# A change to a kernel

A Trainium2 kernel in raw Bass. Each change is traced through the code before it is run; then its result is given, and at the end why.

## The inputs

From the reference program:

~~~python
kernel_name = 'mk_macaron_d1_jaxref_r8_e076c8'
~~~

The reference program's inputs, by name, type and shape:

~~~text
L0_attn_hidden_states: float32 [8, 256, 256]
L0_attn_Wq: float32 [256, 192]
L0_attn_Wk: float32 [256, 192]
L0_attn_Wv: float32 [256, 384]
L0_attn_Wa: float32 [256, 6]
L0_attn_Wb: float32 [256, 6]
L0_attn_Wg: float32 [256, 384]
L0_attn_Wo: float32 [384, 256]
L0_attn_conv_wq: float32 [192, 4]
L0_attn_conv_wk: float32 [192, 4]
L0_attn_conv_wv: float32 [384, 4]
L0_attn_A_log: float32 [6]
L0_attn_dt_bias: float32 [6]
L0_attn_norm_weight: float32 [64]
L0_ffn_gate_w: float32 [8, 256]
L0_ffn_w1: float32 [8, 256, 176]
L0_ffn_w2: float32 [8, 176, 256]
L0_ffn_w3: float32 [8, 256, 176]
L0_ffn_sw1: float32 [256, 176]
L0_ffn_sw2: float32 [176, 256]
L0_ffn_sw3: float32 [256, 176]
~~~

## The kernel

This version passes the check below. Parts that the changes do not touch are left out, as marked.

~~~python
from contextlib import ExitStack
import concourse.bass as bass
from concourse import mybir
ALU = mybir.AluOpType
ACT = mybir.ActivationFunctionType
AX_X = mybir.AxisListType.X
F32 = mybir.dt.float32
F32R = mybir.dt.float32r
BF16 = mybir.dt.bfloat16
I32 = mybir.dt.int32
P = 128
B, T, D = 8, 256, 256
CH = 32
# ... lines 14 to 16 left out
NT = NG * NC
KD = D // P
NP = NT // 2
TOK = NT * P
E, HID = 8, 176
NE = E + 1
UP = 2 * HID
HH = HID // 2
# ... lines 25 to 27 left out
H, DK, DV = 6, 32, 64
QK, VD = H * DK, H * DV
FEAT = 2 * QK + VD
FM = FEAT // P
GAB = VD + 2 * H
KO = VD // P
INST = NT * H
IH = INST // 32
SENT = (6, 3, 3)
assert sum(SENT) * 8 == INST
TAPS = 4
PAD = TAPS - 1
EARLY = 2
POOL_ROWS = 3
EPS = 1e-5
GTOK = NC * P
GX = 2 * GTOK // P + E - 1
NX = NG * GX
MAXT = GTOK // P
TOP = 2
XR, YR, GR = 4, 4, 8
XS = 3
ZW = GX * D // 4
FRONT = 12
JOBS = ([("sh", n) for n in range(FRONT)] + [("ex", x) for x in range(NX)]
        + [("sh", n) for n in range(FRONT, NT)])
NJ = len(JOBS)
EXJ = [q for q, (kind, _) in enumerate(JOBS) if kind == "ex"]
FIRST = [EXJ[g * GX] for g in range(NG)]
LAST = [EXJ[g * GX + GX - 1] for g in range(NG)]
POS1 = 4
PAIRS = E // 2
PP = 3
LOWS, LOWV = PP, PAIRS - PP + 1
def of_kind(kind, q):
    return sum(k == kind for k, _ in JOBS[:q + 1])
def used(total, ring, r):
    return (total - r + ring - 1) // ring
def shared_at(n):
    return [i for kind, i in JOBS if kind == "sh"].index(n) + 1
C_ID, C_TRI, C_STR, C_BLK = 0, P, 2 * P, 3 * P
C_INC = 4 * P
C_NST = C_INC + CH
C_TIE = C_NST + CH
C_TWO = C_TIE + E * E
C_ONE = C_TWO + E
C_LT = C_ONE + E
C_UPTO = C_LT + P
C_FULL = C_UPTO + E * E
C_SLOT = C_FULL + MAXT
C_ALL = C_SLOT + GX + 1
def constants(np):
    c = np.zeros((P, C_ALL), np.float32)
    p = np.arange(P)
    same = p[:, None] // CH == p[None, :] // CH
    c[:, C_ID:C_ID + P] = np.eye(P)
# ... lines 84 to 98 left out
def macaron(nc, x, wq, wk, wv, wg, wa, wb, wo, cwq, cwk, cwv, a_log, dt_bias, nw, gate_w,
# ... lines 100 to 103 left out
    def at(name, off, shape, dt=F32):
        n = 4
        for s in shape[1:]:
            n *= s
        assert off + n <= room, (name, off + n, room)
        return nc.alloc_sbuf_tensor_at(name, shape, dt, offset=base + off)
# ... lines 110 to 112 left out
    xres = at("xres", 0, [P, NT, D])
    xhi = at("xhi", 16 * KB, [P, KD, TOK], F32R)
    xlo = at("xlo", 32 * KB, [P, KD, TOK], F32R)
    xres = at("xres", 0, [P, NT, D])
# ... lines 117 to 119 left out
    ident = at("ident", o, [P, C_ALL])
    o += 4 * C_ALL
    stats = at("stats", o, [P, NT, 6])
    o += 4 * NT * 6
    moments = at("moments", o, [P, NT, 2])
    o += 4 * NT * 2
    vareps = at("vareps", o, [P, NT])
    o += 4 * NT
    stdev = at("stdev", o, [P, NT])
    o += 4 * NT
    rstd = at("rstd", o, [P, NT])
    o += 4 * NT
    offset = at("offset", o, [P, NT])
    o += 4 * NT
    cw = at("cw", o, [P, FM, TAPS])
    o += 4 * FM * TAPS
    alog, dtb = at("alog", o, [P, H]), at("dtb", o + 32, [P, H])
    o += 64
    nwt = at("nwt", o, [P, 1])
    o += 32
    gr = at("gr", o, [P, KD, E])
# ... lines 141 to 146 stand in the diff
    FA = XN + 4 * 4 * D
    triu = ident[:, C_TRI:C_TRI + P]
    strict = ident[:, C_STR:C_STR + P]
    blocks = ident[:, C_BLK:C_BLK + P]
    incl = ident[:, C_INC:C_INC + CH]
    nstrict = ident[:, C_NST:C_NST + CH]
    tie = ident[:, C_TIE:C_TIE + E * E]
    upto = ident[:, C_UPTO:C_UPTO + E * E].rearrange("p (a b) -> p a b", a=E)
    W13B = 4 * NE * KD * UP
    W2B = 4 * NE * 2 * D
    ffn = []
    for f in range(2):
        t = {}
        t["w13h"] = at(f"w13h_{f}", F, [P, NE, KD, UP], F32R)
        t["w13l"] = at(f"w13l_{f}", F + W13B, [P, NE, KD, UP], F32R)
        t["w2h"] = at(f"w2h_{f}", F + 2 * W13B, [HH, NE, 2, D], F32R)
        t["w2l"] = at(f"w2l_{f}", F + 2 * W13B + W2B, [HH, NE, 2, D], F32R)
        t["r13"] = at(f"r13_{f}", F + W13B if f == 0 else 16 * KB, [P, NE, KD, UP])
        t["r2"] = at(f"r2_{f}", F + 2 * W13B + W2B, [HH, NE, 2, D])
# ... lines 166 to 171 stand in the diff
                                ("less", [P, NG, NC, E], F32), ("m01", [P, NG, NC, TOP, E], F32),
                                ("mt", [P, NG, NC, TOP, E], F32), ("s01", [P, NG, NC, TOP], F32),
                                ("den", [P, NG, NC], F32), ("rden", [P, NG, NC], F32),
                                ("full", [P, NG, E, MAXT], F32), ("tiles", [P, NG, E], F32),
                                ("run", [P, NG, E, E], F32), ("ends", [P, NG, E], F32),
                                ("starts", [P, NG, E], F32), ("posb", [P, NG, NC, E], F32),
                                ("own", [P, NG, GX, E], F32), ("owned", [P, NG, GX], F32),
                                ("owner", [P, NG, 32], I32), ("posi", [P, NG, NC * TOP], I32),
                                ("c01", [P, NG, NC, TOP], F32), ("chosen", [P, NG, NC + 1, E], BF16),
                                ("before_b", [P, P], BF16), ("ones_b", [P, P], BF16)):
            if name == "owner":
                r = (r + 63) // 64 * 64
            t[name] = at(f"{name}_{f}", r, shape, dt)
            n = 2 if dt == BF16 else 4
            for d in shape[1:]:
                n *= d
            if name == "xin" and f == 0:
                zero = at("zero", r, [P, ZW])
                assert 4 * ZW <= 4 * XR * D + 4 * XS * KD * P
            if name == "yg":
                assert n >= 4 * NG * NC * E * E
# ... lines 193 to 199 left out
    wo_r = at("wo_r", o, [P, KO, D])
    AEND = o + 4 * KO * D
# ... lines 202 to 206 left out
    woh = at("woh", o, [P, KO, D], F32R)
    wol = at("wol", o + 4 * KO * D, [P, KO, D], F32R)
    o += 8 * KO * D
# ... lines 210 to 213 left out
    wgabh = at("wgabh", o, [P, KD, GAB], F32R)
    wgabl = at("wgabl", o + 4 * KD * GAB, [P, KD, GAB], F32R)
    o += 8 * KD * GAB
    cb = at("cb", o, [P, 2, B, PAD + T])
    o += 8 * B * (PAD + T)
    YS = o
    ysum0 = at("ysum0", YS, [P, B, T])
    y = at("y", o + 4 * B * T, [P, NG, NC, NQ, CH])
    o += 8 * B * T
    assert o <= FEND, (o, FEND)
    SL = 4 * INST * CH
    assert 12 * KD * FEAT >= SL and 2 * SL <= 8 * KD * (FEAT + GAB) + 4 * B * (PAD + T)
    dec = at("dec", BR, [P, INST, CH])
    kT = at("kT", BR + SL, [P, NT, QK])
    qgT = at("qgT", BR + 2 * SL, [P, NT, QK])
    kb = at("kb", YS, [P, NT // 2, QK])
    tt = at("tt", BR + 3 * SL, [P, INST, CH])
    assert o >= BR + 4 * SL
    ab = at("ab", o, [P, NT, 2 * H])
    o += 4 * NT * 2 * H
# ... lines 234 to 242 stand in the diff
    SB = 4 * NG * VD
    dlt, tmpS, tmpR = (at(n, TL + i * SB, [P, NG, VD]) for i, n in enumerate(["dlt", "tmpS", "tmpR"]))
    osq = tmpR
    assert 4 * IH * 256 <= SB
    tmpU = at("tmpU", TL, [P, IH, 256])
    tmpP = at("tmpP", TL + SB, [P, IH, POOL_ROWS * CH])
    oh = at("oh", TL + 3 * SB, [P, NG, KO, P], F32R)
    ol = at("ol", TL + 4 * SB, [P, NG, KO, P], F32R)
    R = at("R", XN, [P, NG, VD])
    rhsd = at("rhsd", TL, [P, INST, CH])
    ltn = at("ltn", TL, [P, INST, CH])
    sqs = [at("sq0", XN, [P, NT // 2, P]), at("sq1", TL + 4 * TOK, [P, NT // 2, P])]
    ysums = [ysum0, at("ysum1", TL, [P, B, T])] * (FM // 2)
    ysums[FM - 1] = at("ysum5", 40 * KB, [P, B, T])
    o = TL + 5 * SB
    assert o >= TL + SL
    kq = at("kq", 16 * KB, [P, 2, NT, QK])
    X = at("X", 16 * KB, [P, IH, CH, CH])
    U = at("U", 16 * KB + SL, [P, IH, CH, CH])
    S = at("S", 42 * KB, [P, 2, NG, VD])
    ps = ctx.enter_context(nc.psum_tensor("ps", [P, 8, 512], F32))
    sorted_x = [nc.dram_tensor(f"sorted_x{g}", [GX * P, D], F32, kind="Internal").ap() for g in range(NG)]
    sorted_y = [nc.dram_tensor(f"sorted_y{g}", [GX * P, D], F32, kind="Internal").ap() for g in range(NG)]
    tri_out = nc.dram_tensor("tri_out", [NQ, INST, CH, CH], F32, kind="Internal").ap()
    inv_in = nc.dram_tensor("inv_in", [NQ, INST, CH, CH], F32, kind="Internal").ap()
    names = (
        "x_in0 x_in1 const_in rw_sh rw_sd rw_p0 rw_p1 rw_p2 rw_p3 rw_2 rgate rattn small_in x_out0 x_out1 tri_w tri_r inv_w inv_a inv_r "
# ... lines 270 to 276 stand in the diff
        "u_init row_ok inv_ok "
        "r_ok R_ok d_ok dlt_ok o_ok o_ev su_ok S_ok "
        "ost_ok osd_ok on_ok ot_ok oh_ok ol_ok wo_ok wo_ev").split()
    s = {n: sem(n) for n in names + [f"xin{r}" for r in range(XR)] + [f"yst{r}" for r in range(YR)]
         + [f"yg{r}" for r in range(GR)]}
    def gview(r):
        return r.rearrange("p (c b t) -> p c b t", c=TPC, b=NQ)
    def acc3(pe, dst, lh, ll, rh, rl, start, stop, **kw):
        pe.matmul(dst, ll, rh, start=start, stop=False, **kw)
        pe.matmul(dst, lh, rl, start=False, stop=False, **kw)
        return pe.matmul(dst, lh, rh, start=False, stop=stop, **kw)
    block = ctx.enter_context(nc.Block())
    def evicted(f, q):
        if JOBS[q][0] == "ex":
            return s["y_ok"], NX * f + of_kind("ex", q)
        return s["sh_ok"], NT * f + of_kind("sh", q)
    @block.sync
    def _(sp):
        def load_up(f, e0, e1, sm):
            t = ffn[f]
            for k in range(KD):
                r = slice(k * P, (k + 1) * P)
                for w, sw, c in ((w1, sw1, slice(0, HID)), (w3, sw3, slice(HID, UP))):
# ... lines 300 to 304 left out
        def load_shared_down(f, sm):
            for k in range(2):
                sp.dma_start(ffn[f]["r2"][:, E, k, :], sw2[k * HH:(k + 1) * HH, :]).then_inc(s[sm], 16)
        def load_down(f):
            for k in range(2):
                sp.dma_start(ffn[f]["r2"][:, 0:E, k, :],
                             w2[:, k * HH:(k + 1) * HH, :].rearrange("e p d -> p e d")).then_inc(s["rw_2"], 16)
# ... lines 312 to 315 left out
        def clear_sorted(g):
            sp.wait_ge(s["zero_ok"], 1)
            rows = sorted_x[g].rearrange("(p r) d -> p (r d)", p=P)
            for i in range(GX * D // ZW):
                sp.dma_start(rows[:, i * ZW:(i + 1) * ZW], zero[:, :]).then_inc(s[f"zeroed{g}"], 16)
        def sorted_tiles(f):
            def load(i):
# ... lines 323 to 327 left out
                if i >= XR:
                    sp.wait_ge(s["t1_ok"], NX * f + i - XR + 1)
                sp.dma_start(ffn[f]["xin"][:, i % XR, :],
                             sorted_x[g][j * P:(j + 1) * P, :]).then_inc(s[f"xin{i % XR}"], 16)
            def store(i):
                g, j = divmod(i, GX)
                sp.wait_ge(s["y_ok"], NX * f + i + 1)
# ... lines 335 to 341 left out
        sp.dma_start(ident[:, :], consts[:, :]).then_inc(s["const_in"], 16)
# ... lines 343 to 408 left out
        for n in range(0, NT, 2):
            g, c = divmod(n, NC)
            sp.wait_ge(s["cmb_ok"], NT + n + 2)
# ... lines 412 to 417 left out
    def _(pe):
        def layernorm(ph, g):
            if ph == 0 and g == 0:
                pe.wait_ge(s["const_in"], 16)
            for n in range(g * NC, (g + 1) * NC):
# ... lines 423 to 427 left out
                for k in range(KD):
                    mm = pe.transpose(ps[:, m % 4, k * 2 * P + (n % 2) * P:k * 2 * P + (n % 2) * P + P],
                                      xn[:, src, k * P:(k + 1) * P], ident[:, C_ID:C_ID + P])
                mm.then_inc(s["tr_ok"], 1)
        def scores(f, g):
            if g == 0:
                pe.wait_ge(s["wgt_lo"], 1)
            for c in range(NC):
# ... lines 436 to 439 left out
                for k in range(KD):
                    mm = acc3(pe, ps[:, 4 + g, 256 + c * E:256 + (c + 1) * E], xhi[:, k, tok], xlo[:, k, tok],
                              gh[:, k, :], gl[:, k, :], k == 0, k == KD - 1, skip_group_check=True)
            mm.then_inc(s["sc_ok"], 1)
        def positions(f, g):
# ... lines 445 to 451 left out
            for n in range(NC):
                later = NC - n
                mm = pe.matmul(ps[:, 4 + g, 320 + (n + 1) * E:320 + (NC + 1) * E].rearrange("p (n e) -> p n e", e=E),
                               t["ones_b"][:, :], chosen[:, g, n:n + 1, :].broadcast_to((P, later, E)),
                               start=False, stop=(n == NC - 1), skip_group_check=True)
            mm.then_inc(s["pos_ok"], 1)
        def feed_forward(f):
            t = ffn[f]
            expert = {}
            def turn_in(q):
                x_ = JOBS[q][1]
                pe.wait_ge(s[f"xin{x_ % XR}"], 16 * (used(NX, XR, x_ % XR) * f + x_ // XR + 1))
                if x_ >= 2:
                    pe.wait_ge(s["xl_ok"], NX * f + x_ - 1)
                for k in range(KD):
                    mm = pe.transpose(ps[:, 2 + x_ % 2, k * P:(k + 1) * P], t["xin"][:, x_ % XR, k * P:(k + 1) * P],
                                      ident[:, C_ID:C_ID + P])
                mm.then_inc(s["t1_ok"], 1)
            def up(q):
                kind, i = JOBS[q]
                if q == 0:
                    pe.wait_ge(s["wlo_sh"], 2 * f + 1)
                if q in FIRST[:1]:
                    pe.wait_ge(s["wlo_p"], LOWS * f + PP)
                    pe.wait_ge(s["wlo_v"], LOWV * f + PAIRS - PP)
                if q >= 2:
                    pe.wait_ge(s["a_ok"], NJ * f + q - 1)
                dst = ps[:, q % 2, 0:UP]
                if kind == "sh":
                    pe.wait_ge(s["xlo_ok"], NP * 2 * f + i // 2 + 1)
                    tok = slice(i * P, (i + 1) * P)
                    for k in range(KD):
                        mm = acc3(pe, dst, xhi[:, k, tok], xlo[:, k, tok], t["w13h"][:, E, k, :], t["w13l"][:, E, k, :],
                                  k == 0, k == KD - 1)
                else:
                    pe.wait_ge(s["xl_ok"], NX * f + i + 1)
                    e = bass.ds(expert[i], 1)
                    for k in range(KD):
                        mm = acc3(pe, dst, t["xh"][:, i % XS, k, :], t["xl"][:, i % XS, k, :],
                                  t["w13h"][:, e, k, :].rearrange("p o c -> p (o c)"),
# ... lines 492 to 503 stand in the diff
                if q == 0:
                    pe.wait_ge(s["wlo_sh"], 2 * f + 2)
# ... lines 506 to 511 stand in the diff
                dst = ps[:, 6 + q % 2, 0:D]
                for k in range(2):
                    if kind == "sh":
                        wh, wl = t["w2h"][:, E, k, :], t["w2l"][:, E, k, :]
                    else:
                        e = bass.ds(expert[i], 1)
                        wh = t["w2h"][:, e, k, :].rearrange("p o c -> p (o c)")
# ... lines 519 to 525 stand in the diff
                    if q == FIRST[g] - 1:
                        pe.wait_ge(s["owner_ok"], NG * f + g + 1)
                        _, regs = nc.values_load_multi_w_load_instructions(
                            t["owner"][0:1, g, 0:GX], engines=[pe.engine], min_val=0, max_val=E - 1,
                            skip_runtime_bounds_check_because="a count of experts, cut off at the last one on VectorE")
                        expert.update({g * GX + j: v for j, v in enumerate(regs)})
                if q < NJ:
# ... lines 533 to 542 stand in the diff
            job = [0]
            def bank():
                n = job[0]
                job[0] += 1
                if n >= 4:
                    pe.wait_ge(s["pj_ev"], n - 3)
                return n % 4
            def features(m):
                for ch in range(NCHUNK):
                    n = bank()
                    c = slice(ch * CHUNK, (ch + 1) * CHUNK)
                    f = slice(m * P, (m + 1) * P)
                    for k in range(KD):
                        mm = acc3(pe, ps[:, n, :], wqkvh[:, k, f], wqkvl[:, k, f], xhi[:, k, c], xlo[:, k, c],
                                  k == 0, k == KD - 1)
                    mm.then_inc(s["pj_ok"], 1)
            def gate_tiles(r):
                for i in range(4 * r, 4 * r + 4):
                    n = bank()
                    c = slice(i * P, (i + 1) * P)
                    for k in range(KD):
                        mm = acc3(pe, ps[:, n, 0:GAB], xhi[:, k, c], xlo[:, k, c], wgabh[:, k, :], wgabl[:, k, :],
                                  k == 0, k == KD - 1)
                    mm.then_inc(s["pj_ok"], 1)
            def turn(m):
                pe.wait_ge(s["conv_ok"], m + 1)
                for r in range(4):
                    if m > 0:
                        pe.wait_ge(s["tq_ev"], 4 * (m - 1) + r + 1)
                    for i in range(4):
                        g, c = divmod(4 * r + i, NC)
                        mm = pe.transpose(ps[:, 4 + r, i * P:(i + 1) * P],
                                          y[:, g, c, :, :].rearrange("p b t -> p (b t)"),
                                          ident[:, C_ID:C_ID + P])
                    mm.then_inc(s["tq_ok"], 1)
# ... lines 578 to 588 left out
        def decays():
            pe.wait_ge(s["pj_ev"], FM * NCHUNK + NT)
            pe.wait_ge(s["g_ok"], 1)
            gall = small["g"][:, :, :].rearrange("p n h -> p (n h)")
            for r, m in enumerate((triu, strict, blocks)):
                mm = pe.matmul(ps[:, 0, r * INST:(r + 1) * INST], m, gall, start=True, stop=True)
            mm.then_inc(s["cum_ok"], 1)
# ... lines 596 to 604 left out
        def grams(turn):
            pe.wait_ge(s["dec_ok"], INST * CH // 512)
            pe.wait_ge(s["ge_ok"], 1)
            for i in range(INST):
# ... lines 609 to 617 left out
                for q in range(NQ):
                    r = slice(CH * q, CH * q + CH)
                    mm = pe.matmul(ps[r, bank, (i % 8) * 2 * CH:(i % 8 + 1) * 2 * CH], kT[r, n, f], kq[r, :, n, f],
                                   start=True, stop=True)
                if i % 8 == 7:
                    mm.then_inc(s["gm_ok"], 1)
            turn(FM - 1)
        def chunk_steps():
# ... lines 626 to 636 left out
            def predict(c):
                pe.wait_ge(s["S_ok"], c)
                for g, h, r, v in each():
                    mm = pe.matmul(ps[r, g, v], kT[r, g * NC + c, h * DK:(h + 1) * DK], S[r, c % 2, g, v],
                                   start=True, stop=True)
                mm.then_inc(s["r_ok"], 1)
            def within(c):
                for g, h, r, v in each():
                    mm = pe.matmul(ps[r, 4 + g, v], dec[r, (g * NC + c) * H + h, :], dlt[r, g, v],
                                   start=(c == 0 and h == 0), stop=True, skip_group_check=True)
                mm.then_inc(s["o_ok"], 1)
            def turn(c):
                pe.wait_ge(s["on_ok"], c + 1)
                for g in range(NG):
                    if c > 0:
                        pe.wait_ge(s["wo_ev"], NG * (c - 1) + g + 1)
                    for k in range(KO):
                        mm = pe.transpose(ps[:, 6 + g, k * P:(k + 1) * P],
                                          qkv[:, g * NC + c, 2 * QK + k * P:2 * QK + (k + 1) * P],
                                          ident[:, C_ID:C_ID + P])
                    mm.then_inc(s["ot_ok"], 1)
            def deltas(c):
# ... lines 659 to 661 left out
                for g, h, r, v in each():
                    mm = pe.matmul(ps[r, 2 + g, v], tt[r, (g * NC + c) * H + h, :], R[r, g, v],
                                   start=True, stop=True)
                mm.then_inc(s["d_ok"], 1)
# ... lines 666 to 670 left out
            def update(c):
                for g, h, r, v in each():
                    mm = pe.matmul(ps[r, g, v], qkv[r, g * NC + c, QK + h * DK:QK + (h + 1) * DK],
                                   dlt[r, g, v], start=True, stop=True)
                mm.then_inc(s["su_ok"], 1)
            def project_out(c):
                for g in range(NG):
                    pe.wait_ge(s["ol_ok"], NG * c + g + 1)
                    for k in range(KO):
                        mm = acc3(pe, ps[:, 6 + g, 0:D], oh[:, g, k, :], ol[:, g, k, :],
                                  woh[:, k, :], wol[:, k, :], k == 0, k == KO - 1)
                    mm.then_inc(s["wo_ok"], 1)
# ... lines 683 to 715 left out
    def _(act):
        def layernorm(ph, g):
            if g == 0 and ph == 1:
                act.wait_ge(s["moe_ok"], 1)
# ... lines 720 to 737 left out
            for m in range(base // 2, base // 2 + NP // 2):
                act.wait_ge(s["tr_ok"], NT * ph + 2 * m + 2)
                act.copy(xhi[:, :, m * 2 * P:(m + 1) * 2 * P],
# ... lines 741 to 747 left out
        def high_shared_up(f):
            act.wait_ge(s["rw_sh"], 16 * 4 * (f + 1))
            act.copy(ffn[f]["w13h"][:, E, :, :], ffn[f]["r13"][:, E, :, :]).then_inc(s["whi_sh"], 1)
        def high_shared_down(f):
            act.wait_ge(s["rw_sd"], 16 * 2 * (f + 1))
            act.copy(ffn[f]["w2h"][:, E, :, :], ffn[f]["r2"][:, E, :, :]).then_inc(s["whi_sh"], 1)
        def high_pair(f, p):
            act.wait_ge(s[f"rw_p{p}"], 16 * 4 * (f + 1))
            es = slice(2 * p, 2 * p + 2)
            act.copy(ffn[f]["w13h"][:, es, :, :], ffn[f]["r13"][:, es, :, :]).then_inc(s["whi_p"], 1)
        def high_down(f):
            act.wait_ge(s["rw_2"], 32 * (f + 1))
            act.copy(ffn[f]["w2h"][:, 0:E, :, :], ffn[f]["r2"][:, 0:E, :, :]).then_inc(s["whi_2"], 1)
        def feed_forward(f):
            t = ffn[f]
            def silu(q):
                act.wait_ge(s["up_ok"], NJ * f + q + 1)
                if q >= 2:
                    act.wait_ge(s["a_ok"], NJ * f + q - 1)
                act.activation(t["sil"][:, q % 2, :], ps[:, q % 2, 0:HID], ACT.Silu).then_inc(s["silu_ok"], 1)
            def high_in(q):
                i = JOBS[q][1]
                act.wait_ge(s["t1_ok"], NX * f + i + 1)
                if i >= XS:
                    act.wait_ge(s["up_ok"], NJ * f + EXJ[i - XS] + 1)
# ... lines 773 to 778 stand in the diff
                act.copy(t["ah"][:, q % 2, :, :],
                         ps[0:HH, 4 + q % 2, 0:D].rearrange("p (k t) -> p k t", k=2)).then_inc(s["ah_ok"], 1)
            def result(q):
                i = JOBS[q][1]
                act.wait_ge(s["dn_ok"], NJ * f + q + 1)
                uses = used(NX, YR, i % YR) * f + i // YR
# ... lines 785 to 799 stand in the diff
                act.wait_ge(s["cmb_ok"], NT + n + 2)
                for q in range(1, NQ, 2):
                    act.dma_start(out[g * NQ + q, c * CH:(c + 2) * CH].rearrange("(c t) d -> t c d", t=CH),
                                  xres[CH * q:CH * q + CH, n:n + 2, :]).then_inc(s["x_out1"], 16)
        def project():
            act.wait_ge(s["rattn"], 16 * 13)
            act.wait_ge(s["moe_ok"], 1)
            act.copy(wqkvh[:, :, :], wqkv_r[:, :, :]).then_inc(s["attn_hi"], 1)
            act.copy(wgabh[:, :, :], wgab_r[:, :, :]).then_inc(s["attn_hi"], 1)
        def convolve():
            act.wait_ge(s["wo_sc"], 1)
            act.copy(woh[:, :, :], wo_r[:, :, :]).then_inc(s["wo_sc"], 1)
            act.wait_ge(s["small_in"], 16 * 11)
            act.wait_ge(s["cbz"], 1)
            def silu_turned(m):
                for r in range(4):
                    act.wait_ge(s["tq_ok"], 4 * m + r + 1)
                    act.activation(qkv[:, 4 * r:4 * r + 4, m * P:(m + 1) * P],
                                   ps[:, 4 + r, :].rearrange("p (n f) -> p n f", n=4),
                                   ACT.Silu).then_inc(s["tq_ev"], 1)
            job = [0]
            def features(m):
                for ch in range(NCHUNK):
# ... lines 823 to 829 left out
                    act.copy(cb[:, m % 2, g * NQ:(g + 1) * NQ, t0:t0 + TPC * CH].rearrange(
# ... lines 831 to 837 left out
            def gate_tiles(r):
                for i in range(4 * r, 4 * r + 4):
# ... lines 840 to 843 left out
                    act.copy(ab[:, i, :], ps[:, n % 4, VD:GAB]).then_inc(s["pj_ev"], 1)
# ... lines 845 to 852 left out
            def decay_and_beta():
                act.wait_ge(s["z_ok"], 1)
                act.activation(small["ez"][:, :, :], small["az"][:, :, :], ACT.Exp, scale=-1.0).then_inc(s["ez_ok"], 1)
                act.activation(small["eb"][:, :, :], ab[:, :, H:2 * H], ACT.Exp, scale=-1.0).then_inc(s["ez_ok"], 1)
                act.activation(alog[:, :], alog[:, :], ACT.Exp).then_inc(s["ez_ok"], 1)
                act.wait_ge(s["w_ok"], 1)
                act.activation(small["lnw"][:, :, :], small["w"][:, :, :], ACT.Ln).then_inc(s["lnw_ok"], 1)
# ... lines 860 to 883 left out
        def chunk_steps():
            flat = "p n h -> p (n h)"
            def outputs(c):
                act.wait_ge(s["o_ok"], c + 1)
                act.wait_ge(s["R_ok"], c + 1)
                for g in range(NG):
                    e = act.copy(qkv[:, g * NC + c, 2 * QK:FEAT], ps[:, 4 + g, 0:VD])
                e.then_inc(s["o_ev"], 1)
            def high(c):
                for g in range(NG):
                    act.wait_ge(s["ot_ok"], NG * c + g + 1)
                    if c > 0:
                        act.wait_ge(s["wo_ok"], NG * (c - 1) + g + 1)
                    act.copy(oh[:, g, :, :].rearrange("p k t -> p (k t)"),
                             ps[:, 6 + g, 0:KO * P]).then_inc(s["oh_ok"], 1)
            def deltas(c):
                act.wait_ge(s["d_ok"], c + 1)
                act.copy(dlt[:, :, :], ps[:, 2:4, 0:VD]).then_inc(s["dlt_ok"], 1)
            def deviation(c):
                cs = slice(c * NG * H, (c + 1) * NG * H)
                act.wait_ge(s["ost_ok"], c + 1)
                act.activation(small["ostd"][:, :, :].rearrange(flat)[:, cs],
                               small["orms"][:, :, :].rearrange(flat)[:, cs], ACT.Sqrt).then_inc(s["osd_ok"], 1)
            for c in range(NC + 2):
                if 0 < c <= NC:
                    outputs(c - 1)
                if c >= 2:
                    high(c - 2)
                if c < NC:
                    deltas(c)
                if 0 < c <= NC:
# ... lines 915 to 920 stand in the diff
        sigmoid(0, 0)
        high_pair(0, 0)
        high_pair(0, 1)
        high_pair(0, 2)
        layernorm(0, 1)
        sigmoid(0, 1)
        high_pair(0, 3)
        high_down(0)
        feed_forward(0)
        project()
        layernorm(1, 0)
        layernorm(1, 1)
        convolve()
        chunk_steps()
        act.wait_ge(s["ot_ok"], NT)
        act.wait_ge(s["on_ok"], NC)
        high_shared_up(1)
        for p in range(PAIRS):
            high_pair(1, p)
        act.wait_ge(s["wo_ev"], NT)
        high_shared_down(1)
# ... lines 942 to 949 left out
    def _(pool):
        def constants_for_positions(f):
# ... lines 952 to 954 left out
            pool.tensor_copy(t["before_b"][:, :], ident[:, C_LT:C_LT + P]).then_inc(s["init_ok"], 1)
        def low_shared(f):
            t = ffn[f]
            for i, (w, r) in enumerate((("w13", "r13"), ("w2", "r2"))):
                pool.wait_ge(s["whi_sh"], 2 * f + i + 1)
                pool.tensor_tensor(t[w + "l"][:, E, :, :], t[r][:, E, :, :], t[w + "h"][:, E, :, :].bitcast(F32),
                                   ALU.subtract).then_inc(s["wlo_sh"], 1)
        def low_pair(f, p):
            t = ffn[f]
            pool.wait_ge(s["whi_p"], PAIRS * f + p + 1)
            for e in (2 * p, 2 * p + 1):
                ins = pool.tensor_tensor(t["w13l"][:, e, :, :], t["r13"][:, e, :, :], t["w13h"][:, e, :, :].bitcast(F32),
                                         ALU.subtract)
# ... lines 968 to 977 left out
        def gather(f, g):
# ... lines 979 to 981 left out
            for n in range(NC):
                for k in range(TOP):
                    slot = (g * NC + n) * TOP + k
                    if slot >= GR:
                        pool.wait_ge(s["cmb_ok"], NT * f + (slot - GR) // TOP + 1)
# ... lines 987 to 990 left out
        def attention():
            pool.wait_ge(s["moe_ok"], 1)
            pool.memset(cb[:, :, :, 0:PAD], 0.0).then_inc(s["cbz"], 1)
            pool.wait_ge(s["attn_hi"], 2)
            pool.tensor_tensor(wqkvl[:, :, :], wqkv_r[:, :, :], wqkvh[:, :, :].bitcast(F32),
                               ALU.subtract).then_inc(s["attn_lo"], 1)
            pool.tensor_tensor(wgabl[:, :, :], wgab_r[:, :, :], wgabh[:, :, :].bitcast(F32),
                               ALU.subtract).then_inc(s["attn_lo"], 1)
            pool.wait_ge(s["wo_sc"], 2)
            pool.tensor_tensor(wol[:, :, :], wo_r[:, :, :], woh[:, :, :].bitcast(F32),
                               ALU.subtract).then_inc(s["wo_sc"], 1)
# ... lines 1002 to 1004 left out
            gall = small["g"][:, :, :].rearrange("p n h -> p (n h)")
# ... lines 1006 to 1037 left out
            pool.tensor_tensor(vv, vv, small["beta"][:, :, :].unsqueeze(3).broadcast_to((P, NT, H, DV)),
# ... lines 1039 to 1059 left out
        pool.wait_ge(s["const_in"], 16)
        constants_for_positions(0)
        pool.wait_ge(s["wgt_hi"], 1)
        pool.tensor_tensor(gl[:, :, :], gr[:, :, :], gh[:, :, :].bitcast(F32), ALU.subtract).then_inc(s["wgt_lo"], 1)
# ... lines 1064 to 1082 left out
    def _(v):
# ... lines 1084 to 1101 left out
        def layernorm(ph, g):
# ... lines 1103 to 1107 left out
            def normal(n):
                if ph == 1 and n >= 4:
                    v.wait_ge(s["tr_ok"], NT * ph + n - 3)
                v.tensor_scalar(xn[:, n % 4 if ph == 1 else n, :], xres[:, n, :], moments[:, n, 0:1], rstd[:, n:n + 1],
                                ALU.subtract, ALU.mult).then_inc(s["xn_even"], 1)
# ... lines 1113 to 1115 left out
            for m in range(base // 2, base // 2 + NP // 2):
# ... lines 1117 to 1120 left out
                v.tensor_tensor(xlo[:, :, c], ps[:, m % 4, :].rearrange("p (k t) -> p k t", k=KD),
                                xhi[:, :, c].bitcast(F32), ALU.subtract).then_inc(s["xlo_ok"], 1)
        def low_pair(f, p):
# ... lines 1124 to 1126 left out
            v.tensor_tensor(t["w13l"][:, es, :, :], t["r13"][:, es, :, :], t["w13h"][:, es, :, :].bitcast(F32),
                            ALU.subtract).then_inc(s["wlo_v"], 1)
        def low_down(f):
            t = ffn[f]
            v.wait_ge(s["whi_2"], f + 1)
            v.tensor_tensor(t["w2l"][:, 0:E, :, :], t["r2"][:, 0:E, :, :], t["w2h"][:, 0:E, :, :].bitcast(F32),
                            ALU.subtract).then_inc(s["wlo_v"], 1)
        def route(f, g):
# ... lines 1135 to 1138 left out
            pick = ident[:, C_TWO:C_TWO + E].unsqueeze(1).broadcast_to((P, NC, E))
            pick1 = ident[:, C_ONE:C_ONE + E].unsqueeze(1).broadcast_to((P, NC, E))
# ... lines 1141 to 1147 left out
            link(v.tensor_tensor(rank, rank, less, ALU.subtract))
# ... lines 1149 to 1151 left out
            link(v.tensor_tensor(m01[:, :, 1, :], mt[:, :, 0, :], m01[:, :, 0, :], ALU.subtract))
# ... lines 1153 to 1159 left out
                                        op0=ALU.mult, op1=ALU.mult))
            v.wait_ge(s["pos_ok"], NG * f + g + 1)
            rows = ps[:, 4 + g, 320:320 + NC * E].rearrange("p (n e) -> p n e", e=E)
            total = ps[:, 4 + g, 320 + NC * E:320 + (NC + 1) * E]
            link(v.tensor_tensor(t["full"][:, g], total.unsqueeze(2).broadcast_to((P, E, MAXT)),
                                 ident[:, C_FULL:C_FULL + MAXT].unsqueeze(1).broadcast_to((P, E, MAXT)), ALU.is_gt))
            link(v.tensor_reduce(t["tiles"][:, g], t["full"][:, g], AX_X, ALU.add))
            link(v.tensor_tensor(t["run"][:, g], upto, t["tiles"][:, g].unsqueeze(1).broadcast_to((P, E, E)), ALU.mult))
            link(v.tensor_reduce(t["ends"][:, g], t["run"][:, g], AX_X, ALU.add))
            link(v.tensor_tensor(t["starts"][:, g], t["ends"][:, g], t["tiles"][:, g], ALU.subtract))
            link(v.scalar_tensor_tensor(out=t["posb"][:, g], in0=t["starts"][:, g].unsqueeze(1).broadcast_to((P, NC, E)),
                                        scalar=float(P), in1=rows, op0=ALU.mult, op1=ALU.add))
            link(v.tensor_tensor(mt, m01, t["posb"][:, g].unsqueeze(2).broadcast_to((P, NC, TOP, E)), ALU.mult))
            link(v.tensor_reduce(t["s01"][:, g], mt, AX_X, ALU.add))
            v.tensor_copy(t["posi"][:, g, :], t["s01"][:, g].rearrange("p n k -> p (n k)")).then_inc(s["posi_ok"], 1)
            link(v.tensor_tensor(t["own"][:, g], ident[:, C_SLOT:C_SLOT + GX].unsqueeze(2).broadcast_to((P, GX, E)),
                                 t["ends"][:, g].unsqueeze(1).broadcast_to((P, GX, E)), ALU.is_gt))
            link(v.tensor_reduce(t["owned"][:, g], t["own"][:, g], AX_X, ALU.add))
            v.tensor_scalar(t["owner"][:, g, 0:GX], t["owned"][:, g], float(E - 1), None, ALU.min).then_inc(s["owner_ok"], 1)
        def feed_forward(f):
            t = ffn[f]
# ... lines 1181 to 1187 stand in the diff
                i = JOBS[q][1]
                v.wait_ge(s["xh_ok"], NX * f + i + 1)
                if i >= XS:
                    v.wait_ge(s["up_ok"], NJ * f + EXJ[i - XS] + 1)
# ... lines 1192 to 1202 stand in the diff
                v.scalar_tensor_tensor(out=xres[:, n, :], in0=ps[:, 6 + q % 2, 0:D], scalar=0.5, in1=xres[:, n, :],
                                       op0=ALU.mult, op1=ALU.add).then_inc(s["sh_ok"], 1)
            def combine(n):
                g, c = divmod(n, NC)
                v.wait_ge(s["sh_ok"], NT * f + shared_at(n))
                for k in range(TOP):
                    slot = (n * TOP + k) % GR
                    v.wait_ge(s[f"yg{slot}"], 16 * (used(NT * TOP, GR, slot) * f + n * TOP // GR + 1))
                    ins = v.scalar_tensor_tensor(out=xres[:, n, :], in0=t["yg"][:, slot, :], scalar=t["c01"][:, g, c, k:k + 1],
                                                 in1=xres[:, n, :], op0=ALU.mult, op1=ALU.add)
                    if k == 0:
                        link(ins)
                ins.then_inc(s["cmb_ok"], 1)
                if f == 0:
                    v.wait_ge(s["cmb_ok"], n + 1)
# ... lines 1218 to 1232 stand in the diff
                    if q == LAST[0] + 8 + 2 * n:
                        combine(n)
            for n in range(NC, NT):
                combine(n)
            v.wait_ge(s["cmb_ok"], NT * (f + 1))
            v.sem_inc(s["moe_ok"], 1)
        def convolve():
            m_ = small
            def tap(m, i):
                link(v.scalar_tensor_tensor(out=ysums[m][:, :, :], in0=cb[:, m % 2, :, i:i + T],
                                            scalar=cw[:, m, i:i + 1], in1=ysums[m][:, :, :],
                                            op0=ALU.mult, op1=ALU.add))
            def taps(m):
                v.wait_ge(s["tap_ok"], m + 1)
                v.wait_ge(s["cbz"], 1)
                for i in range(1, PAD):
                    tap(m, i)
            def last_tap(m):
                if m > 0:
                    v.wait_ge(s["tq_ok"], 4 * m)
                for b in range(B):
# ... lines 1254 to 1267 left out
            def softplus_in():
# ... lines 1269 to 1273 left out
                v.scalar_tensor_tensor(out=m_["az"][:, :, :], in0=m_["z"][:, :, :], scalar=-1.0,
                                       in1=m_["z"][:, :, :], op0=ALU.mult, op1=ALU.max).then_inc(s["z_ok"], 1)
            def softplus_mid():
                v.wait_ge(s["ez_ok"], 3)
                link(v.tensor_scalar(m_["w"][:, :, :], m_["ez"][:, :, :], 1.0, None, ALU.add))
                v.tensor_scalar(m_["isone"][:, :, :], m_["w"][:, :, :], 1.0, None, ALU.is_equal).then_inc(s["w_ok"], 1)
                link(v.tensor_scalar(m_["eb"][:, :, :], m_["eb"][:, :, :], 1.0, None, ALU.add))
                v.reciprocal(m_["beta"][:, :, :], m_["eb"][:, :, :]).then_inc(s["beta_ok"], 1)
            def decay():
                v.wait_ge(s["lnw_ok"], 1)
                v.wait_ge(s["w_ok"], 1)
                v.tensor_tensor(m_["lnw"][:, :, :], m_["lnw"][:, :, :], m_["isone"][:, :, :], ALU.add)
                link(v.scalar_tensor_tensor(out=m_["w"][:, :, :], in0=m_["w"][:, :, :], scalar=-1.0,
                                            in1=m_["isone"][:, :, :], op0=ALU.add, op1=ALU.add))
                link(v.reciprocal(m_["w"][:, :, :], m_["w"][:, :, :]))
                link(v.tensor_tensor(m_["lnw"][:, :, :], m_["lnw"][:, :, :], m_["ez"][:, :, :], ALU.mult))
                link(v.tensor_tensor(m_["lnw"][:, :, :], m_["lnw"][:, :, :], m_["w"][:, :, :], ALU.mult))
                link(v.scalar_tensor_tensor(out=m_["sp"][:, :, :], in0=m_["z"][:, :, :], scalar=0.0,
                                            in1=m_["lnw"][:, :, :], op0=ALU.max, op1=ALU.add))
# ... lines 1293 to 1312 left out
            for r in range(2):
# ... lines 1314 to 1320 left out
                v.tensor_tensor(kb[:, :, :].rearrange("p n (h d) -> p n h d", h=H), k4,
                                small["beta"][:, half, :].unsqueeze(3).broadcast_to((P, NT // 2, H, DK)),
# ... lines 1323 to 1342 left out
        def from_start():
# ... lines 1344 to 1348 left out
            link(v.tensor_tensor(small["bG"][:, :, :], small["beta"][:, :, :], G4, ALU.mult))
# ... lines 1350 to 1366 left out
        def chunk_steps():
# ... lines 1368 to 1370 left out
            def residues(c):
# ... lines 1372 to 1376 left out
                bg = small["bG"][:, c:NT:NC, :].unsqueeze(3).broadcast_to((P, NG, H, DV))
                link(v.tensor_tensor(tmpR[:, :, :].rearrange(heads, h=H),
                                     ps[:, 0:2, 0:VD].rearrange(heads, h=H), bg, ALU.mult))
                v.tensor_tensor(R[:, :, :], vb, tmpR[:, :, :], ALU.subtract).then_inc(s["R_ok"], 1)
# ... lines 1381 to 1385 left out
            def low(c):
                for g in range(NG):
                    v.wait_ge(s["oh_ok"], NG * c + g + 1)
                    v.tensor_tensor(ol[:, g, :, :].rearrange("p k t -> p (k t)"), ps[:, 6 + g, 0:KO * P],
                                    oh[:, g, :, :].rearrange("p k t -> p (k t)").bitcast(F32),
                                    ALU.subtract).then_inc(s["ol_ok"], 1)
            def mean_square(c):
                cs = slice(c * NG * H, (c + 1) * NG * H)
                ov = qkv[:, c:NT:NC, 2 * QK:FEAT]
                rms = small["orms"][:, :, :].rearrange(flat)[:, cs]
# ... lines 1396 to 1406 left out
            def normalize(c):
                ov = qkv[:, c:NT:NC, 2 * QK:FEAT]
                ov4 = ov.rearrange(heads, h=H)
                std = small["ostd"][:, :, :].rearrange(flat)[:, c * NG * H:(c + 1) * NG * H]
# ... lines 1411 to 1415 left out
            def residual(c):
                for g in range(NG):
                    n = g * NC + c
                    v.wait_ge(s["wo_ok"], NG * c + g + 1)
                    v.tensor_tensor(xres[:, n, :], xres[:, n, :], ps[:, 6 + g, 0:D], ALU.add).then_inc(s["wo_ev"], 1)
# ... lines 1421 to 1473 left out
def kernel(**inputs):
# ... lines 1475 to 1491 left out
    args.append(nc.dram_tensor("out_0_dram", (B, T, D), _mybir.dt.float32, kind="ExternalOutput").ap())
# ... lines 1493 to 1495 left out
~~~

## The check

Each version is built for the chip and then run in the instruction-level simulator with its race detector on. The run must end, and the outputs must be finite and agree with the reference within bounds. A version can fail by a data race, a semaphore race, a deadlock, NaN or inf, wrong values, a read of memory that it has not written, or a refusal by the build. The simulator fills memory that was never written with NaN and refuses most reads of bytes that still belong to an earlier tile.

## Change 1, to the kernel above

~~~diff
--- before.py
+++ after.py
@@ -141,6 +141,8 @@
     gh = at("gh", o + 4 * KD * E, [P, KD, E], F32R)
     gl = at("gl", o + 8 * KD * E, [P, KD, E], F32R)
     o += 12 * KD * E
+    ident_r = at("ident_r", o, [P, P], F32R)
+    o += 4 * P
     XN = (o + 63) // 64 * 64
     xn = at("xn", XN, [P, NT, D])
     F = XN + 4 * NT * D
@@ -166,6 +168,7 @@
         r = F + 2 * W13B + 2 * W2B
         for name, shape, dt in (("xin", [P, XR, D], F32), ("xh", [P, XS, KD, P], F32R), ("xl", [P, XS, KD, P], F32R),
                                 ("sil", [P, 2, HID], F32), ("a", [P, 2, HID], F32),
+                                ("th", [P, 2, HID], F32R), ("tl", [P, 2, HID], F32R),
                                 ("ah", [HH, 2, 2, P], F32R), ("al", [HH, 2, 2, P], F32R),
                                 ("ysb", [P, YR, D], F32), ("yg", [P, GR, D], F32),
                                 ("sc", [P, NG, NC, E], F32), ("rank", [P, NG, NC, E], F32),
@@ -234,9 +237,11 @@
     ss_qk = at("ss_qk", o, [P, NT, 2 * H])
     o += 4 * NT * 2 * H
     small = {}
-    for n in ["z", "az", "ez", "w", "lnw", "isone", "sp", "g", "eb", "beta", "bG", "orms", "ostd"]:
+    for n in ["z", "az", "ez", "w", "lnw", "isone", "sp", "g", "eb", "beta"]:
         small[n] = at("sm_" + n, o, [P, NT, H])
         o += 4 * NT * H
+    for n, dead in (("bG", 5), ("orms", 3), ("ostd", 2)):
+        small[n] = at("sm_" + n, o - 4 * NT * H * dead, [P, NT, H])
     ge = at("ge", o, [P, 3, INST])
     o += 12 * INST
     TL = o
@@ -270,7 +275,7 @@
         "init_ok zero_ok zeroed0 zeroed1 whi_sh whi_p whi_2 wlo_sh wlo_p wlo_v wgt_hi wgt_lo attn_hi attn_lo wo_sc "
         "st_ok ln_var ln_sd offset_ok xn_even xn_odd tr_ok xhi_ok xlo_ok "
         "sc_ok sig_ok chosen_ok pos_ok posi_ok owner_ok disp0 disp1 "
-        "t1_ok xh_ok xl_ok up_ok silu_ok a_ok t2_ok ah_ok al_ok dn_ok y_ok sh_ok cmb_ok moe_ok "
+        "t1_ok xh_ok xl_ok up_ok silu_ok a_ok idr_ok th_ok tl_ok t2_ok ah_ok al_ok dn_ok y_ok sh_ok cmb_ok moe_ok "
         "cbz pj_ok pj_ev tap_ok conv_ok tq_ok tq_ev dch "
         "sq_ok l2_ss l2_sd unit_ok q_unit z_ok ez_ok w_ok lnw_ok g_ok beta_ok "
         "cum_ok ge_ok rhsd_ok dec_ok kb_ok qk_ok kT_ok qT_ok mask_ok gm_ok gm_ev scaled_ok kE_ok "
@@ -492,12 +497,16 @@
                                   t["w13l"][:, e, k, :].rearrange("p o c -> p (o c)"), k == 0, k == KD - 1)
                 mm.then_inc(s["up_ok"], 1)
             def turn_hidden(q):
-                pe.wait_ge(s["a_ok"], NJ * f + q + 1)
+                if q == 0:
+                    pe.wait_ge(s["idr_ok"], 1)
+                pe.wait_ge(s["tl_ok"], NJ * f + q + 1)
                 if q >= 2:
+                    pe.wait_ge(s["ah_ok"], NJ * f + q - 1)
                     pe.wait_ge(s["al_ok"], NJ * f + q - 1)
-                for k in range(2):
-                    mm = pe.transpose(ps[0:HH, 4 + q % 2, k * P:(k + 1) * P], t["a"][:, q % 2, k * HH:(k + 1) * HH],
-                                      ident[:, C_ID:C_ID + P])
+                for i, part in enumerate(("th", "tl")):
+                    for k in range(2):
+                        mm = pe.matmul(ps[0:HH, 4 + q % 2, (2 * i + k) * P:(2 * i + k + 1) * P],
+                                       t[part][:, q % 2, k * HH:(k + 1) * HH], ident_r[:, :], start=True, stop=True)
                 mm.then_inc(s["t2_ok"], 1)
             def down(q):
                 kind, i = JOBS[q]
@@ -506,6 +515,7 @@
                 if q in FIRST[:1]:
                     pe.wait_ge(s["wlo_p"], LOWS * f + LOWS)
                     pe.wait_ge(s["wlo_v"], LOWV * f + LOWV)
+                pe.wait_ge(s["ah_ok"], NJ * f + q + 1)
                 pe.wait_ge(s["al_ok"], NJ * f + q + 1)
                 if q >= 2:
                     pe.wait_ge(*evicted(f, q - 2))
@@ -519,7 +529,7 @@
                         wl = t["w2l"][:, e, k, :].rearrange("p o c -> p (o c)")
                     mm = acc3(pe, dst, t["ah"][:, q % 2, k, :], t["al"][:, q % 2, k, :], wh, wl, k == 0, k == 1)
                 mm.then_inc(s["dn_ok"], 1)
-            for q in range(NJ + 2):
+            for q in range(NJ + 3):
                 if q == POS1:
                     positions(f, 1)
                 for g in range(NG):
@@ -533,10 +543,10 @@
                     up(q)
                 if q + 2 < NJ and JOBS[q + 2][0] == "ex":
                     turn_in(q + 2)
-                if 1 <= q <= NJ:
-                    turn_hidden(q - 1)
-                if q >= 2:
-                    down(q - 2)
+                if 2 <= q <= NJ + 1:
+                    turn_hidden(q - 2)
+                if q >= 3:
+                    down(q - 3)
         def project():
             pe.wait_ge(s["xlo_ok"], 2 * NP)
             pe.wait_ge(s["attn_lo"], 2)
@@ -773,6 +783,11 @@
                 act.copy(t["xh"][:, i % XS, :, :],
                          ps[:, 2 + i % 2, 0:D].rearrange("p (k t) -> p k t", k=KD)).then_inc(s["xh_ok"], 1)
             def high_hidden(q):
+                act.wait_ge(s["a_ok"], NJ * f + q + 1)
+                if q >= 2:
+                    act.wait_ge(s["t2_ok"], NJ * f + q - 1)
+                act.copy(t["th"][:, q % 2, :], t["a"][:, q % 2, :]).then_inc(s["th_ok"], 1)
+            def high_turned(q):
                 act.wait_ge(s["t2_ok"], NJ * f + q + 1)
                 if q >= 2:
                     act.wait_ge(s["dn_ok"], NJ * f + q - 1)
@@ -785,15 +800,17 @@
                 if uses:
                     act.wait_ge(s[f"yst{i % YR}"], 16 * uses)
                 act.copy(t["ysb"][:, i % YR, :], ps[:, 6 + q % 2, 0:D]).then_inc(s["y_ok"], 1)
-            for q in range(NJ + 2):
+            for q in range(NJ + 3):
                 if q < NJ:
                     silu(q)
                 if q + 2 < NJ and JOBS[q + 2][0] == "ex":
                     high_in(q + 2)
                 if 1 <= q <= NJ:
                     high_hidden(q - 1)
-                if q >= 2 and JOBS[q - 2][0] == "ex":
-                    result(q - 2)
+                if 2 <= q <= NJ + 1:
+                    high_turned(q - 2)
+                if q >= 3 and JOBS[q - 3][0] == "ex":
+                    result(q - 3)
         def store_results():
             for n in range(0, NT, 2):
                 g, c = divmod(n, NC)
@@ -915,6 +932,8 @@
                     deviation(c - 1)
         act.wait_ge(s["rgate"], 32)
         act.copy(gh[:, :, :], gr[:, :, :]).then_inc(s["wgt_hi"], 1)
+        act.wait_ge(s["const_in"], 16)
+        act.copy(ident_r[:, :], ident[:, C_ID:C_ID + P]).then_inc(s["idr_ok"], 1)
         layernorm(0, 0)
         high_shared_up(0)
         high_shared_down(0)
@@ -1181,7 +1200,8 @@
             def product(q):
                 v.wait_ge(s["silu_ok"], NJ * f + q + 1)
                 if q >= 2:
-                    v.wait_ge(s["t2_ok"], NJ * f + q - 1)
+                    v.wait_ge(s["th_ok"], NJ * f + q - 1)
+                    v.wait_ge(s["tl_ok"], NJ * f + q - 1)
                 v.tensor_tensor(t["a"][:, q % 2, :], t["sil"][:, q % 2, :], ps[:, q % 2, HID:UP],
                                 ALU.mult).then_inc(s["a_ok"], 1)
             def low_in(q):
@@ -1192,11 +1212,17 @@
                 v.tensor_tensor(t["xl"][:, i % XS, :, :], ps[:, 2 + i % 2, 0:D].rearrange("p (k t) -> p k t", k=KD),
                                 t["xh"][:, i % XS, :, :].bitcast(F32), ALU.subtract).then_inc(s["xl_ok"], 1)
             def low_hidden(q):
+                v.wait_ge(s["th_ok"], NJ * f + q + 1)
+                if q >= 2:
+                    v.wait_ge(s["t2_ok"], NJ * f + q - 1)
+                v.tensor_tensor(t["tl"][:, q % 2, :], t["a"][:, q % 2, :], t["th"][:, q % 2, :].bitcast(F32),
+                                ALU.subtract).then_inc(s["tl_ok"], 1)
+            def low_turned(q):
                 v.wait_ge(s["ah_ok"], NJ * f + q + 1)
                 if q >= 2:
                     v.wait_ge(s["dn_ok"], NJ * f + q - 1)
-                v.tensor_tensor(t["al"][:, q % 2, :, :], ps[0:HH, 4 + q % 2, 0:D].rearrange("p (k t) -> p k t", k=2),
-                                t["ah"][:, q % 2, :, :].bitcast(F32), ALU.subtract).then_inc(s["al_ok"], 1)
+                v.tensor_copy(t["al"][:, q % 2, :, :],
+                              ps[0:HH, 4 + q % 2, D:2 * D].rearrange("p (k t) -> p k t", k=2)).then_inc(s["al_ok"], 1)
             def add_shared(q):
                 n = JOBS[q][1]
                 v.wait_ge(s["dn_ok"], NJ * f + q + 1)
@@ -1218,15 +1244,17 @@
                     e = v.bn_stats(stats[:, n, :], xres[:, n, :])
                     if c == NC - 1:
                         e.then_inc(s["st_ok"], 1)
-            for q in range(NJ + 2):
+            for q in range(NJ + 3):
                 if q < NJ:
                     product(q)
                 if q + 2 < NJ and JOBS[q + 2][0] == "ex":
                     low_in(q + 2)
                 if 1 <= q <= NJ:
                     low_hidden(q - 1)
-                if q >= 2 and JOBS[q - 2][0] == "sh":
-                    add_shared(q - 2)
+                if 2 <= q <= NJ + 1:
+                    low_turned(q - 2)
+                if q >= 3 and JOBS[q - 3][0] == "sh":
+                    add_shared(q - 3)
                 if q == 2:
                     route(f, 1)
                 for n in range(NC):
~~~

### Trace

1. The diff, hunk by hunk.
- `ident_r`, [P, P] F32R, 512 bytes, placed before `XN`; `XN`, `F` and `FA` shift.
- `th`, `tl`, [P, 2, HID] F32R, 1408 bytes each, per FFN.
- `bG`, `orms`, `ostd` placed on older `small` buffers.
- New semaphores `idr_ok`, `th_ok`, `tl_ok`.
- PE `turn_hidden`: four matmuls against `ident_r`, filling columns 0:512 of bank 4 + q % 2; was two transposes into 0:256.
- PE `down`: an added `ah_ok` wait.
- PE loop: NJ + 3 trips, `turn_hidden(q - 2)`, `down(q - 3)`.
- ACT: `high_hidden` copies `a` to `th`; `high_turned` does the PSUM copy; loop one stage longer; `ident_r` is filled.
- Vector: `product` waits on `th_ok` and `tl_ok`; `low_hidden` makes `tl`; `low_turned` copies columns 256:512 to `al`; loop one stage longer.

2. Space. The attention chain gains 512 bytes and loses 3 * 4 * 16 * 6 = 1152. The FFN chain gains 512 + 2816 = 3328. If the left-out start of the constants is at 48 KiB, `F` is near 70720, the weights take 87552 and the list about 40.8 KB, ending near 199 KB, against the roughly 208 KiB that the Trainium skill's SBUF page gives as usable. `room` is in left-out lines, but no refusal shows.

3. Aliases. After ten names, `dead` 5, 3, 2 give indices 5, 7, 8: `isone`, `g`, `eb`. `isone` is last read in the printed code by linked vector operations of `decay`, before `from_start` writes `bG`. `eb` is read by the `beta` reciprocal, long before `deviation` writes `ostd`. `g` is read by PE `decays` and by Pool in left-out lines; `orms` is written in the chunk steps, after the decays have fed the grams. Pool's closing wait is left out, so that part cannot be settled further.

4. Operands. `th` slice [128, 88] as stationary and `ident_r` [128, 128] as moving give [88, 128], the transposed half. Both F32R operands are written as F32R: ACT's copy for `th` and `ident_r`, vector's subtract for `tl`. `ident_r` is written after `const_in`, and PE waits `idr_ok` 1 at q = 0. Each matmul has start and stop set. The PSUM page says a starting matmul clears bits and not data, so the four results stand side by side in one bank.

5. Ring of two on `a`, `th`, `tl`. For q = 2, `product` waits `th_ok` 1 and `tl_ok` 1 (both readers of `a` slot 0). `high_hidden(2)` and `low_hidden(2)` wait `t2_ok` 1. `th` slot 0 is also read by `low_hidden(0)`; `a_ok` 3 follows `tl_ok` 1, so that is covered. PSUM bank reuse by `turn_hidden(2)` waits `ah_ok` 1 and `al_ok` 1. `ah`/`al` reuse waits `dn_ok` 1. Those rings hold for FFN 0, and the bases NJ * f carry them to FFN 1.

6. Is there a cycle in the new pipeline? At trip 3 PE does `up(3)` (needs `a_ok` 2), `turn_hidden(1)` (needs `tl_ok` 2, from vector trip 2 before `route`) and `down(0)` (needs `al_ok` 1, from `low_turned(0)` in vector trip 2, also before `route`). All are available. The last trip, NJ + 2, runs only `down(NJ - 1)` and its eviction. No cycle appears.

7. Who else uses columns 256:512 of banks 4 and 5? `scores` writes `ps[:, 4 + g, 256 + c * E:...]`, columns 256:320. `positions` writes columns 320:392 of bank 4 + g, and `route` reads them back through `rows` and `total`. Old `turn_hidden` stopped at column 256, so it never met them. Now it covers them. For g = 1 this is bank 5, used by odd jobs.

8. Are the scores lost? ACT runs `sigmoid(0, 0)` and `sigmoid(0, 1)` before `feed_forward(0)`, and `turn_hidden` needs `th` from inside it. The scores have been consumed by then.

9. Positions for group 1, by hand. Vector trip 2: `product(2)`, `low_hidden(1)` (`tl_ok` 2), `low_turned(0)`, then `route(f, 1)`, which blocks at `v.wait_ge(s["pos_ok"], NG * f + g + 1)`. PE trip 3 runs `turn_hidden(1)`: bank 5, with `tl` of job 1 in columns 256:512. PE trip 4 starts with `if q == POS1: positions(f, 1)`, which writes columns 320:392 of bank 5. Only then does `pos_ok` rise, `route` end and vector reach trip 3, where `low_turned(1)` reads `ps[0:HH, 5, 256:512]`.

10. Does any line move that read ahead of the write? None can: `low_turned(1)` stands after `route(f, 1)` on the same queue, and `route` waits for the positions matmuls. Columns 320:384 are k = 0, tokens 64 to 127; columns 384:392 are k = 1, tokens 0 to 7. `al` for job 1 therefore receives position counts, up to hundreds, in place of residues of rounding. `down(1)` multiplies them by `w2h`, and `add_shared(1)` adds half the product to `xres[:, 1, :]`. The result is finite and far off.

11. The counts themselves: `positions` accumulates with `start=False` over bits that `turn_hidden(1)` may have set in these columns. The first matmul's flag is in left-out lines. If it does not start a group, small `tl` values are added too. Step 10 does not need this.

12. Ordering of bank 5 between engines. Formerly `low_hidden(1)` waited `ah_ok` 2 before `route`, so ACT's read preceded `positions`. Now ACT's `high_turned(1)` reads bank 5, columns 0:256, after `t2_ok` 2, and no printed wait puts it before `positions(f, 1)`; `down(0)` asks only for `ah_ok` 1. The bytes are disjoint, but the PSUM page treats one bank and quadrant as a collision. `route` would have to run its vector chain to `chosen` before `positions` starts; it can begin that chain while PE is still in trip 3, so in time the ACT copy most likely ends first. This is a possible bank conflict.

13. Weighing. The overwrite of job 1's low half occurs on every schedule and in both FFNs. The bank conflict of step 12 depends on how the detector judges disjoint columns and on timing, and could be reported first. The forecast is wrong values, with a data race as the main alternative.

Verdict before the run: it gives wrong values (chance of passing: 3 in 100).

### Result

The version failed with a data race.

~~~text
PsumBankConflict: PSUM bank conflict (core 0): PE WRITE(ps) and the earlier Activation READ(ps) both use PSUM bank 5, partitions 0-31, and nothing orders them: the earlier instruction is Activation instruction #38 and engine PE is only synchronized with Activation instructions through #35.
Prior Instruction I-10557 : ACT TensorCopy wait:S[t2_ok]>=2 out=[dt.float32r@ah_0_85_set+256:[[512, 88], [1, 256]]] in=[dt.float32@ps_set+2560:[[4096, 88], [1, 256]]]  update:S[ah_ok]++1
Current Instruction I-955 :  PE Matmult wait:S[init_ok]>=3 out=[dt.float32@ps_set+2880:[[4096, 128], [1, 72]]] in=[dt.bfloat16@chosen_0_109_set+72:[[144, 128], [1, 72]], dt.bfloat16@before_b_0_110_set:[[128, 128], [1, 128]]] start_tensor_calc=True stop_tensor_calc=False tile_size=(128, 128) tile_position=(0, 0) 
~~~

## Trying a fix

Step 12 found it: Activation #38 is `high_turned(1)` (`t2_ok` 2), and PE's +2880 write is `positions(f, 1)`, column 320 of bank 5. Steps 9 and 10 add the overwrite. Both reads must precede `positions`, so `route(f, 1)` must follow `low_turned(1)`; a PE wait alone would deadlock.

~~~diff
--- before.py
+++ after.py
@@ -1256,5 +1256,5 @@
                 if q >= 3 and JOBS[q - 3][0] == "sh":
                     add_shared(q - 3)
-                if q == 2:
+                if q == 3:
                     route(f, 1)
                 for n in range(NC):
~~~

In vector trip 3, `low_turned(1)` waits `ah_ok` 2 and drains bank 5 before `route` yields `chosen`, so both reads precede `positions`. Trip 3 needs only PE trip 3, and `positions` still opens trip 4, so no cycle appears. `turn_hidden(3)` needs `tl_ok` 4, raised after `route` has read the counts. The hidden risk is the aliasing of `orms` onto `g`, whose last Pool reader is left out; it is likely ordered earlier. Chance of passing: 84 in 100.

The patched version passed the check.

The run confirms that the moved `route(f, 1)` removes the conflict and that outputs agree; the patched version was not run on a chip. It cures the fault, with `chosen` ordering `positions` likely through left-out lines. "must follow `low_turned(1)`" is too strong: `route(f, 1)` and `positions(f, 1)` could instead both come before `turn_hidden(1)`. "a PE wait alone would deadlock" holds for `al_ok` 2; `ah_ok` 2 would leave the overwrite. Route's earlier start is given up.

## Why change 1 failed

The rule comes from the PSUM page: two engines on one bank and quadrant collide even at disjoint columns.

In the kernel before the change, PE trip 3 ran `down(1)`, which waited `al_ok` 2. The vector's old `low_hidden(1)` raised that only after `ah_ok` 2, so both reads of bank 5 were finished before `if q == POS1:` at trip 4. After the change, trip 3 runs `down(0)`, whose waits on these two reach only `ah_ok` 1 and `al_ok` 1, and `route(f, 1)` in vector trip 2 follows only `low_turned(0)`, so neither path orders ACT's read of bank 5.

A chip could be hit when timing overlaps the two accesses, and the overwrite gives wrong values on any timing (neither run on a chip).

The trace in hindsight. Step 13 went wrong. Step 12 had found the reported pair and written that "no printed wait puts it before `positions(f, 1)`", but it added that "in time the ACT copy most likely ends first", and step 13 made the conflict depend on timing and on how disjoint columns are judged. The message faults the pair because "nothing orders them", and the PSUM page says disjoint columns still collide. The missing order was thus as certain as the overwrite, and it is met when `positions` issues, before outputs are compared.

Step 12 also named only the vector path as the former protection. The more direct one was on PE's own queue: `down(1)` at trip 3 with its `al_ok` wait, displaced by `down(q - 3)`.

On step 11's open point, the message shows the 72-column positions matmul with `start_tensor_calc=True`, so it does not add onto `tl` values. The overwrite of steps 9 and 10 follows from the code but was not shown by the failing run; the patched version does not have it, since `low_turned(1)` now stands before `route(f, 1)`.

To carry over. When a pipeline gains a stage and a PSUM result grows into the rest of its bank, recheck each one-off user of that bank at its fixed trip number, both for overwritten columns and for the waits that ordered other engines' reads before it. An unordered pair of accesses by two engines in one bank and quadrant counts as a race whatever the likely timing.
